# A change to a kernel

A Trainium2 kernel in raw Bass. Each change is traced through the code before it is run; then its result is given, and at the end why.

## The inputs

From the reference program:

~~~python
kernel_name = 'mk_adj_preln_d1_adj_r2_a1c786'
_drawn_inputs = setup_inputs
def setup_inputs(seed: int=0):
    np.random.seed(seed)
    _w = jnp.asarray
    def _rec_inputs():
        import jax
        import jax.numpy as jnp
        _gk = jax.random.key(seed)
        x = -0.0005207 + 1.001 * jax.random.normal(jax.random.fold_in(_gk, 1), (8, 1024, 64), jnp.float32)
        _a = jax.random.bernoulli(jax.random.fold_in(_gk, 2), 0.0078125, (8, 1024, 1024))
        adj = _a.astype(jnp.int32)
        return (x, adj)
    x, adj = _rec_inputs()
    def _L0_gnn_setup():
        import jax, jax.numpy as jnp
        import numpy as np
        B, M, D, H, NBT = (128, 128, 64, 8, 5)
        NEG_SLOPE = 0.2
        key = jax.random.key(seed)
        ks = jax.random.split(key, 10)
        s = 1.0 / np.sqrt(D)
        sp = 1.0 / np.sqrt(D * H)
        return {'atom_embeddings': jax.random.normal(ks[0], (B, M, D), dtype=jnp.float32), 'edges': jax.random.randint(ks[1], (B, M, M), 0, NBT, dtype=jnp.int32), 'Wq': jax.random.normal(ks[2], (D, D * H), dtype=jnp.float32) * s, 'bq': jnp.zeros((D * H,), dtype=jnp.float32), 'Wk': jax.random.normal(ks[3], (D, D * H), dtype=jnp.float32) * s, 'bk': jnp.zeros((D * H,), dtype=jnp.float32), 'Wv': jax.random.normal(ks[4], (D, D * H), dtype=jnp.float32) * s, 'bv': jnp.zeros((D * H,), dtype=jnp.float32), 'edge_bias': jax.random.normal(ks[5], (NBT, H), dtype=jnp.float32) * 0.1, 'Wp': jax.random.normal(ks[6], (D * H, D), dtype=jnp.float32) * sp, 'bp': jnp.zeros((D,), dtype=jnp.float32)}
    _L0_gnn_all = _L0_gnn_setup()
    _L0_gnn_in = {k: v for k, v in _L0_gnn_all.items() if k in ('Wq', 'bq', 'Wk', 'bk', 'Wv', 'bv', 'edge_bias', 'Wp', 'bp')}
    del _L0_gnn_all
    return {'x': x, 'adj': adj, 'L0_gnn_Wq': _L0_gnn_in['Wq'], 'L0_gnn_bq': _L0_gnn_in['bq'], 'L0_gnn_Wk': _L0_gnn_in['Wk'], 'L0_gnn_bk': _L0_gnn_in['bk'], 'L0_gnn_Wv': _L0_gnn_in['Wv'], 'L0_gnn_bv': _L0_gnn_in['bv'], 'L0_gnn_edge_bias': _L0_gnn_in['edge_bias'], 'L0_gnn_Wp': _L0_gnn_in['Wp'], 'L0_gnn_bp': _L0_gnn_in['bp']}
def setup_inputs(seed=0):
    import zlib
    import numpy as np
    out = dict(_drawn_inputs(seed))
    spreads = {'L0_gnn_bq': (0.0, 0.8),
     'L0_gnn_bk': (0.0, 0.8),
     'L0_gnn_bv': (0.0, 0.1),
     'L0_gnn_bp': (0.0, 0.1)}
    factors = {'L0_gnn_edge_bias': 6.929}
    for name, (base, spread) in spreads.items():
        noise = np.random.default_rng([zlib.crc32(name.encode()), seed]).standard_normal(out[name].shape)
        drawn = base * np.exp(spread * noise) if base else spread * noise
        out[name] = jnp.asarray(drawn.astype(out[name].dtype))
    for name, factor in factors.items():
        out[name] = (out[name] * factor).astype(out[name].dtype)
    return out
~~~

## The kernel

This version passes the check below. Parts that the changes do not touch are left out, as marked.

~~~python
from contextlib import ExitStack
import concourse.bass as bass
from concourse import mybir
ALU = mybir.AluOpType
ACT = mybir.ActivationFunctionType
AX_X = mybir.AxisListType.X
F32 = mybir.dt.float32
F32R = mybir.dt.float32r
BF16 = mybir.dt.bfloat16
I32 = mybir.dt.int32
P = 128
NEG = -(2.0 ** 100)
LEAST = -3.0e38
EPS = 1e-5
def preln_graph_attention(nc, x, adj, Wq, bq, Wk, bk, Wv, bv, edge_bias, Wp, bp, out):
    B, M, D = x.shape
    H = edge_bias.shape[1]
    assert (D, H, M % (8 * P)) == (64, 8, 0) and M == 1024
    TILES = B * M // P
    TPG = M // P
# ... lines 21 to 29 stand in the diff
    adj_tiles = adj.rearrange("b (t p) n -> (b t) p n", p=P)
    with ExitStack() as ctx:
        def sb(name, shape, dt=F32):
# ... lines 33 to 44 stand in the diff
        out_const = sb("out_const", [P, D])
# ... lines 46 to 68 stand in the diff
                         for i in range(3))
        bq_col, bk_col, bv_col, bqk = (temp[:, 2816 + 4 * i:2820 + 4 * i] for i in range(4))
        bp_row = temp[0:1, 2832:2896]
        eb_row = temp[0:1, 2896:2904].rearrange("p (c a) -> p a c", a=2)
        ones = temp[:, 2944:3072]
        wp_bv = temp[:, 3072:3328].rearrange("p (c d) -> p c d", c=PAIRS)
        head_const = temp[:, 3328:3336]
        h_doubled = temp[:, 4096:6144].rearrange("p (s t a d) -> p s t a d", s=4, t=MT, a=2)
        row_sum = temp[:, 3392:3456]
        row_var = temp[:, 3456:3520]
        row_std = temp[:, 3520:3584]
        row_rstd = temp[:, 3584:3648]
        u_parts = sb("u_parts", [P, H], F32R)
        bank = [ctx.enter_context(nc.psum_tensor(f"bank{i}", [P, 1024 if i < 2 else 512], F32)) for i in range(6)]
        score_banks = bank[0:2]
        turn_banks = bank[2:4]
        o_bank = bank[4]
        misc = bank[5]
# ... lines 87 to 90 left out
        ones_ready = sem("ones_ready")
# ... lines 92 to 94 left out
        h_ready = sem("h_ready")
# ... lines 96 to 100 left out
        folded = sem("folded")
        h_doubled_ready = sem("h_doubled_ready")
        h_turned = sem("h_turned")
        h_hi = sem("h_hi")
# ... lines 105 to 110 stand in the diff
        v_copied = sem("v_copied")
        q_products = sem("q_products")
        q_hi = sem("q_hi")
# ... lines 114 to 130 stand in the diff
        out_products = sem("out_products")
        res_ready = sem("res_ready")
# ... lines 133 to 140 stand in the diff
            for i in range(2):
                sp.dma_start(x_all[:, 32 * i:32 * i + 32, :], x_tiles[:, 32 * i:32 * i + 32, :]).then_inc(x_in[i], 16)
            for dst, src in ((wq_in, Wq), (wk_in, Wk), (wv_in, Wv),
                             (wp_in, Wp.rearrange("(c p) d -> p c d", p=P))):
                sp.dma_start(dst, src).then_inc(weights_in, 16)
            for dst, src in ((bq_col, bq), (bk_col, bk), (bv_col, bv)):
                with nc.allow_non_contiguous_dma(reason="three vectors of 512"):
                    sp.dma_start(dst, src.rearrange("(c p) -> p c", p=P)).then_inc(weights_in, 16)
            sp.dma_start(bp_row, bp.rearrange("(a d) -> a d", a=1)).then_inc(weights_in, 16)
            sp.dma_start(temp[0:1, 2896:2904], edge_bias[1:2, :]).then_inc(weights_in, 16)
# ... lines 151 to 174 stand in the diff
        def _(pool):
            nc.gpsimd.memset(ident[:, :], 0.0).then_inc(ident_zero, 1)
            pool.wait_ge(ident_zero, 1)
# ... lines 178 to 184 stand in the diff
                pool.nop(nofuse=True)
                nc.gpsimd.tensor_scalar(masks[:, t, :], adj_in[:, t % 2, :], 1.0, 0.0, ALU.min, ALU.max)\
                    .then_inc(clamped, 1)
                pool.wait_ge(clamped, k + 1)
# ... lines 189 to 198 stand in the diff
                    pool.wait_ge(h_turned, k - 3)
# ... lines 200 to 215 stand in the diff
            pe.wait_ge(ident_ready, 1)
            for src, dst, c0 in ((wq_in, turn_banks[0], 0), (wk_in, turn_banks[0], 256), (wv_in, turn_banks[1], 0)):
                for c in range(PAIRS):
                    last = pe.transpose(dst[:, c0 + D * c:c0 + D * c + D], src[:, P * c:P * c + P], ident[0:D, 0:D])
            last.then_inc(w_turned, 1)
            pe.wait_ge(wT_ready, 3)
            pe.wait_ge(ones_ready, 1)
            pe.wait_ge(bias_products, PAIRS + 1)
            for a in range(2):
                rows = slice(D * a, D * a + D)
                first, second = score_banks[a][:, 0:512], score_banks[a][:, 512:1024]
# ... lines 227 to 234 left out
                last = pe.matmul(sums, ones[0:1, :], eb_row[:, a, :], start=False, stop=True)
            last.then_inc(fold_ready, 1)
# ... lines 237 to 239 left out
            pe.matmul(turn_banks[0][:, 0:D], ones[0:1, :], bp_row, start=False, stop=True).then_inc(fold_ready, 1)
            pe.wait_ge(h_ready, 2)
            pe.wait_ge(folded, 6)
            def turn_h(k):
                if k >= 4:
                    pe.wait_ge(h_lo, k - 3)
                pe.wait_ge(h_doubled_ready, 2 * k + 2)
                dst = score_banks[k % 4 // 2][:, 512 * (k % 2):512 * (k % 2) + 512]
                for t in range(MT):
                    last = pe.transpose(dst[:, P * t:P * t + P],
                                        h_doubled[:, k % 4, t].rearrange("p a d -> p (a d)"), ident[:, :])
                last.then_inc(h_turned, 1)
            def beta_block(k):
# ... lines 253 to 345 stand in the diff
                t = slice(32 * i, 32 * i + 32)
                act.wait_ge(ln_step, 2 * i + 2)
                nc.scalar.activation(x_sq[:, t, :], x_all[:, t, :], ACT.Square).then_inc(squares_ready, 1)
            act.wait_ge(ln_step, 5)
# ... lines 350 to 352 left out
            u_hi = u_parts[0:D, :].rearrange("p (c a) -> p a c", a=2)
            for a in range(2):
                nc.scalar.activation(g_hi[:, a], score_banks[a][0:D, 0:256].rearrange("p (c d) -> p c d", d=D),
                                     ACT.Copy, scale=QSCALE).then_inc(hi_weights, 1)
                nc.scalar.activation(u_hi[:, a], score_banks[a][0:D, 256:260], ACT.Copy, scale=QSCALE)\
# ... lines 358 to 420 stand in the diff
                t = slice(32 * i, 32 * i + 32)
                dve.wait_ge(x_in[i], 16)
                nc.vector.tensor_reduce(row_sum[:, t], x_all[:, t, :], AX_X, ALU.add).then_inc(ln_step, 1)
                dve.wait_ge(ln_step, 2 * i + 1)
                nc.vector.scalar_tensor_tensor(x_all[:, t, :], row_sum[:, t].unsqueeze(2).to_broadcast([P, 32, D]),
                                               -1.0 / D, x_all[:, t, :], ALU.mult, ALU.add).then_inc(ln_step, 1)
            dve.wait_ge(squares_ready, 2)
            nc.vector.tensor_reduce(row_sum, x_sq, AX_X, ALU.add).then_inc(bias_products, 1)
            dve.wait_ge(weights_in, 16 * 9)
            dve.wait_ge(bias_products, 1)
            nc.vector.tensor_scalar(row_var, row_sum, 1.0 / D, EPS, ALU.mult, ALU.add).then_inc(ln_step, 1)
# ... lines 432 to 436 left out
            for dst, src in ((wqT, turn_banks[0][:, 0:256]), (wkT, turn_banks[0][:, 256:512]),
                             (wvT, turn_banks[1][:, 0:256])):
                nc.vector.tensor_copy(dst, src.rearrange("p (c d) -> p c d", d=D)).then_inc(wT_ready, 1)
            dve.wait_ge(std_ready, 1)
            nc.vector.reciprocal(row_rstd, row_std).then_inc(ln_step, 1)
            dve.wait_ge(ln_step, 6)
            for i in range(2):
                t = slice(32 * i, 32 * i + 32)
                nc.vector.scalar_tensor_tensor(h_rows[:, t, :], x_all[:, t, :], 0.0,
                                               row_rstd[:, t].unsqueeze(2).to_broadcast([P, 32, D]),
                                               ALU.max, ALU.mult).then_inc(h_ready, 1)
# ... lines 448 to 452 left out
            for a in range(2):
                rows = slice(D * a, D * a + D)
                first, second = score_banks[a][:, 0:512], score_banks[a][:, 512:1024]
                nc.vector.scalar_tensor_tensor(g_lo[:, a], first[0:D, 0:256].rearrange("p (c d) -> p c d", d=D),
                                               QSCALE, g_hi[:, a].bitcast(F32), ALU.mult, ALU.subtract)
                nc.vector.scalar_tensor_tensor(u_lo[:, a], first[0:D, 256:260], QSCALE, u_hi[:, a].bitcast(F32),
                                               ALU.mult, ALU.subtract).then_inc(folded, 1)
                nc.vector.tensor_copy(vp[rows, :, :], second[rows, 0:256].rearrange("p (c d) -> p c d", d=D))
                nc.vector.tensor_scalar(q_bias[rows, :], second[rows, 256:260], QSCALE, None, ALU.mult)\
                    .then_inc(folded, 1)
                nc.vector.tensor_copy(head_const.rearrange("p (c a) -> p a c", a=2)[:, a],
                                      (o_bank, misc)[a][:, 0:PAIRS])
# ... lines 465 to 471 stand in the diff
            for k in range(2 * B):
                last = nc.vector.tensor_tensor(beta[:, 32 * k:32 * k + 32].rearrange("p (h t) -> p h t", h=H),
# ... lines 474 to 551 stand in the diff
    import numpy as _np
    import concourse.bacc as _bacc
    from concourse import mybir as _mybir
# ... lines 555 to 557 left out
    for name in _INS:
        a = _np.ascontiguousarray(inputs[name])
        arrays[f"in_{name}_dram"] = a
        args.append(nc.dram_tensor(f"in_{name}_dram", a.shape, _mybir.dt.from_np(a.dtype), kind="ExternalInput").ap())
    shape = tuple(inputs["x"].shape)
# ... lines 563 to 566 left out
~~~

## The check

Each version is built for the chip and then run in the instruction-level simulator with its race detector on. The run must end, and the outputs must be finite and agree with the reference within bounds. A version can fail by a data race, a semaphore race, a deadlock, NaN or inf, wrong values, a read of memory that it has not written, or a refusal by the build. The simulator fills memory that was never written with NaN and refuses most reads of bytes that still belong to an earlier tile.

## Change 1, to the kernel above

~~~diff
--- before.py
+++ after.py
@@ -21,9 +21,12 @@
     MT = TPG // 2
     BLK = MT * P
     PAIRS = H // 2
-    GPB = 2 * H
-    LAG = 3
+    UNITS = 2 * H * MT
     QSCALE = 1.0 / 8.0
+    RELU, Y, TURN, EXP = 3, 4, 5, 6
+    PV, O_COPY, DEN, DEN_INV, ROWS, NORM, PAIR, PROJECT, FINAL = 15, 22, 21, 22, 23, 24, 25, 26, 27
+    QT = 5
+    K0 = 20
     x_tiles = x.rearrange("b (t p) d -> p (b t) d", p=P)
     x_blocks = x.rearrange("b (k t p) d -> (b k) p t d", p=P, t=MT)
     out_blocks = out.rearrange("b (k t p) d -> (b k) p t d", p=P, t=MT)
@@ -33,12 +36,12 @@
             return ctx.enter_context(nc.sbuf_tensor(name, shape, dt))
         def sem(name):
             return ctx.enter_context(nc.semaphore(name))
-        h_twice_hi = sb("h_twice_hi", [P, B * M], F32R)
-        h_twice_lo = sb("h_twice_lo", [P, B * M], F32R)
-        h_rows = sb("h_rows", [P, TILES, D])
-        v_ones = sb("v_ones", [P, TPG, D + 1])
-        beta = sb("beta", [P, 4 * TILES * 2])
-        beta_quarter = sb("beta_quarter", [P, 4 * TILES * 2])
+        h_twice_hi = sb("h_twice_hi", [P, 2 * M], F32R)
+        h_twice_lo = sb("h_twice_lo", [P, 2 * M], F32R)
+        v_next = sb("v_next", [P, TPG, D])
+        v_now = sb("v_now", [P, TPG, D])
+        ones_col = sb("ones_col", [P, 1])
+        beta = sb("beta", [P, B * UNITS])
         g_parts = sb("g_parts", [P, H * D], F32R)
         q_bias = sb("q_bias", [P, PAIRS])
         vp = sb("vp", [P, PAIRS, D])
@@ -46,23 +49,29 @@
         ident = sb("ident", [P, P])
         w = sb("w", [P, 8, M])
         r = sb("r", [P, 2, M])
-        pt = sb("pt", [P, 2, TPG, BLK])
+        pt = sb("pt", [P, 2, 2, TPG, BLK])
+        sum4 = sb("sum4", [P, TPG // 2, BLK])
+        sum2 = sb("sum2", [P, TPG // 4, BLK])
+        sum1 = sb("sum1", [P, 2, BLK])
         masks = sb("masks", [P, TPG, M], BF16)
         adj_in = sb("adj_in", [P, 2, M], I32)
-        qt = sb("qt", [P, 2, BLK], F32R)
-        o_copy = sb("o_copy", [D + 1, BLK])
-        o_norm = sb("o_norm", [P, MT, 2, D])
+        qt = sb("qt", [P, 2, 2, BLK], F32R)
+        o_copy = sb("o_copy", [P, BLK])
+        o_norm = sb("o_norm", [P, MT, 2 * D])
         o_turned = sb("o_turned", [P, PAIRS, BLK])
         x_res = sb("x_res", [P, 2, MT, D])
         out_rows = sb("out_rows", [P, 2, MT, D])
         wmax = sb("wmax", [P, 2, MT])
-        vmax = sb("vmax", [P, MT])
-        vmax_leaky = sb("vmax_leaky", [P, MT])
-        shift = sb("shift", [P, MT])
-        den_inv = sb("den_inv", [P, MT])
+        shift_neg = sb("shift_neg", [P, MT])
+        shift = sb("shift", [P, 2, MT])
+        den_inv = sb("den_inv", [P, MT * 2])
+        h_store = nc.dram_tensor("h_store", (P, TILES, D), F32, kind="Internal").ap()
+        hi_store = nc.dram_tensor("hi_store", (P, B * M), F32R, kind="Internal").ap()
+        lo_store = nc.dram_tensor("lo_store", (P, B * M), F32R, kind="Internal").ap()
         x_all = w[:, 0:4, :].rearrange("p s (t d) -> p (s t) d", d=D)
         x_sq = w[:, 4:8, :].rearrange("p s (t d) -> p (s t) d", d=D)
-        temp = pt[:, :, :, :].rearrange("p s t m -> p (s t m)")
+        temp = pt[:, :, :, :, :].rearrange("p s a t m -> p (s a t m)")
+        h_rows = temp[:, 8192:12288].rearrange("p (t d) -> p t d", d=D)
         wq_in, wk_in, wv_in = (temp[0:D, 512 * i:512 * i + 512] for i in range(3))
         wp_in = temp[:, 1536:1792].rearrange("p (c d) -> p c d", c=PAIRS)
         wqT, wkT, wvT = (temp[:, 2048 + 256 * i:2304 + 256 * i].rearrange("p (c d) -> p c d", c=PAIRS)
@@ -105,6 +114,10 @@
         h_lo = sem("h_lo")
         beta_products = sem("beta_products")
         beta_ready = sem("beta_ready")
+        h_stored = sem("h_stored")
+        parts_stored = [sem(f"parts_stored{i}") for i in range(4)]
+        parts_in = sem("parts_in")
+        v_in = sem("v_in")
         adj_landed = [sem(f"adj_landed{i}") for i in range(2)]
         clamped = sem("clamped")
         masks_ready = sem("masks_ready")
@@ -114,17 +127,19 @@
         q_lo = sem("q_lo")
         scores_ready = sem("scores_ready")
         scores_taken = sem("scores_taken")
-        vmax_ready = sem("vmax_ready")
-        leaky_ready = sem("leaky_ready")
+        neg_ready = sem("neg_ready")
         shift_ready = sem("shift_ready")
         relu_ready = sem("relu_ready")
         y_ready = sem("y_ready")
         y_turned = sem("y_turned")
         probs_ready = sem("probs_ready")
+        pair_sums = sem("pair_sums")
+        key_sums = sem("key_sums")
         pv_done = sem("pv_done")
         o_copied = sem("o_copied")
+        den_products = sem("den_products")
+        den_ready = sem("den_ready")
         o_rows = sem("o_rows")
-        den_ready = sem("den_ready")
         o_normed = sem("o_normed")
         pair_turned = sem("pair_turned")
         pair_copied = sem("pair_copied")
@@ -133,8 +148,10 @@
         out_ready = sem("out_ready")
         x_res_in = [sem(f"x_res_in{i}") for i in range(2)]
         out_done = [sem(f"out_done{i}") for i in range(2)]
-        def graph_of(b, g):
-            return (b, g) if g < GPB else ((b + 1) % B, g - GPB)
+        def graph_of(b, k):
+            return (b, k) if k < UNITS else ((b + 1) % B, k - UNITS)
+        def later(count, least=1):
+            return not isinstance(count, int) or count >= least
         block = ctx.enter_context(nc.Block())
         @block.sync
         def _(sp):
@@ -151,24 +168,56 @@
             for half in range(2):
                 sp.dma_start(x_res[:, half], x_blocks[half]).then_inc(x_res_in[half], 16)
             def load_adj(b, src_b, t):
-                k = TPG * b + t
-                if not isinstance(k, int) or k >= 2:
-                    sp.wait_ge(masks_ready, k - 1)
+                i = TPG * b + t
+                if later(i, 2):
+                    sp.wait_ge(masks_ready, i - 1)
                 sp.dma_start(adj_in[:, t % 2, :], adj_tiles[bass.ds(TPG * src_b + t, 1)].rearrange("a p n -> (a p) n"))\
                     .then_inc(adj_landed[t % 2], 16)
-            for t in range(TPG):
+            def load_parts(slot, src_b):
+                for dst, src in ((h_twice_hi, hi_store), (h_twice_lo, lo_store)):
+                    sp.dma_start(dst[:, bass.ds(M * slot, M)], src[:, bass.ds(M * src_b, M)]).then_inc(parts_in, 16)
+            def load_v(src_b):
+                sp.dma_start(v_next[:, :, :], h_store[:, bass.ds(TPG * src_b, TPG), :]).then_inc(v_in, 16)
+            for t in range(2):
+                load_adj(0, 0, t)
+            sp.wait_ge(h_ready, 2)
+            sp.dma_start(h_store, h_rows).then_inc(h_stored, 16)
+            for k in range(2 * B):
+                sp.wait_ge(h_lo, k + 1)
+                sp.dma_start(hi_store[:, BLK * k:BLK * k + BLK], h_twice_hi[:, BLK * (k % 4):BLK * (k % 4) + BLK])\
+                    .then_inc(parts_stored[k % 4], 16)
+                sp.dma_start(lo_store[:, BLK * k:BLK * k + BLK], h_twice_lo[:, BLK * (k % 4):BLK * (k % 4) + BLK])\
+                    .then_inc(parts_stored[k % 4], 16)
+            sp.wait_ge(h_stored, 16)
+            load_v(0)
+            for i in range(4):
+                sp.wait_ge(parts_stored[i], 32 * 2 * B // 4)
+            sp.wait_ge(beta_products, 2 * B)
+            load_parts(0, 0)
+            for t in range(2, TPG):
                 load_adj(0, 0, t)
             with sp.Fori(0, B) as b:
                 nxt = (b + 1) % B
                 for half in range(2):
-                    for t in range(MT * half, MT * half + MT):
-                        load_adj(b + 1, nxt, t)
+                    load_adj(b + 1, nxt, MT * half)
+                    load_adj(b + 1, nxt, MT * half + 1)
+                    if half == 0:
+                        sp.wait_ge(scores_ready, UNITS * b + 1)
+                        load_parts(nxt % 2, nxt)
+                        sp.wait_ge(v_copied, b + 1)
+                        load_v(nxt)
+                        load_adj(b + 1, nxt, 2)
+                        load_adj(b + 1, nxt, 3)
                     sp.wait_ge(out_ready, 2 * b + half + 1)
                     sp.dma_start(out_blocks[bass.ds(2 * b + half, 1)].rearrange("a p t d -> p (a t) d"),
                                  out_rows[:, half]).then_inc(out_done[half], 16)
                     sp.wait_ge(out_done[half], 16 * b + 16)
                     sp.dma_start(x_res[:, half], x_blocks[bass.ds(2 * nxt + half, 1)]
                                  .rearrange("a p t d -> p (a t) d")).then_inc(x_res_in[half], 16)
+                    if half == 0:
+                        continue
+                    load_adj(b + 1, nxt, 6)
+                    load_adj(b + 1, nxt, 7)
             for half in range(2):
                 sp.wait_ge(x_res_in[half], 16 * (B + 1))
         @block.gpsimd
@@ -178,7 +227,7 @@
             nc.gpsimd.affine_select(out=ident[:, :], in_=ident[:, :], compare_op=ALU.not_equal, fill=1.0, base=0,
                                     pattern=[[-1, P]], channel_multiplier=1).then_inc(ident_ready, 1)
             nc.gpsimd.memset(ones, 1.0).then_inc(ones_ready, 1)
-            nc.gpsimd.memset(v_ones[:, :, D:D + 1], 1.0).then_inc(ones_ready, 1)
+            nc.gpsimd.memset(ones_col[:, :], 1.0).then_inc(ones_ready, 1)
             def make_mask(b, t):
                 k = TPG * b + t
                 pool.wait_ge(adj_landed[t % 2], 16 * (MT * b + t // 2 + 1))
@@ -189,10 +238,20 @@
                 pool.nop(nofuse=True)
                 nc.gpsimd.tensor_scalar(masks[:, t, :], masks[:, t, :], -1.0, -NEG, ALU.add, ALU.mult)\
                     .then_inc(masks_ready, 1)
-            def copy_v(src_b):
-                nc.gpsimd.tensor_copy(v_ones[:, :, 0:D], h_rows[:, bass.ds(TPG * src_b, TPG), :]).then_inc(v_copied, 1)
-            for t in range(TPG):
-                make_mask(0, t)
+            def copy_v(b):
+                pool.wait_ge(v_in, 16 * b + 16)
+                nc.gpsimd.tensor_copy(v_now[:, :, :], v_next[:, :, :]).then_inc(v_copied, 1)
+            def sum_keys(b, p, a):
+                i = 2 * (PAIRS * 2 * b + p) + a
+                probs = pt[:, p % 2, a, :, :]
+                pool.wait_ge(probs_ready, 2 * MT * i + 2 * MT)
+                nc.gpsimd.tensor_tensor(sum4[:, :, :], probs[:, 0:4, :], probs[:, 4:8, :], ALU.add).then_inc(pair_sums, 1)
+                pool.wait_ge(pair_sums, 2 * i + 1)
+                nc.gpsimd.tensor_tensor(sum2[:, :, :], sum4[:, 0:2, :], sum4[:, 2:4, :], ALU.add).then_inc(pair_sums, 1)
+                if later(i, 2):
+                    pool.wait_ge(den_products, i // 2 if isinstance(i, int) else PAIRS * 2 * b + p)
+                pool.wait_ge(pair_sums, 2 * i + 2)
+                nc.gpsimd.tensor_tensor(sum1[:, a, :], sum2[:, 0, :], sum2[:, 1, :], ALU.add).then_inc(key_sums, 1)
             for k in range(2 * B):
                 pool.wait_ge(h_ready, k // B + 1)
                 if k >= 4:
@@ -200,16 +259,22 @@
                 for a in range(2):
                     nc.gpsimd.tensor_copy(h_doubled[:, k % 4, :, a, :], h_rows[:, MT * k:MT * k + MT, :])\
                         .then_inc(h_doubled_ready, 1)
+            for t in range(TPG):
+                make_mask(0, t)
             copy_v(0)
             with pool.Fori(0, B) as b:
-                pool.wait_ge(scores_taken, 64 * b + 32)
-                for t in range(MT):
-                    make_mask(b + 1, t)
-                pool.wait_ge(scores_taken, 64 * b + 64)
+                for p in range(2 * PAIRS):
+                    sum_keys(b, p, 0)
+                    if p in (4, 5):
+                        pool.wait_ge(scores_taken, UNITS * b + UNITS // 2)
+                        make_mask(b + 1, 2 * (p - 4))
+                        make_mask(b + 1, 2 * (p - 4) + 1)
+                    sum_keys(b, p, 1)
+                pool.wait_ge(scores_taken, UNITS * b + UNITS)
                 for t in range(MT, TPG):
                     make_mask(b + 1, t)
-                pool.wait_ge(pv_done, GPB * b + GPB)
-                copy_v((b + 1) % B)
+                pool.wait_ge(pv_done, 2 * PAIRS * (b + 1))
+                copy_v(b + 1)
         @block.tensor
         def _(pe):
             pe.wait_ge(weights_in, 16 * 9)
@@ -253,93 +318,115 @@
                 pe.wait_ge(h_lo, k + 1)
                 for t in range(MT * k, MT * k + MT):
                     dst = turn_banks[1][:, H * t:H * t + H]
-                    pe.matmul(dst, h_twice_hi[:, P * t:P * t + P], u_parts[:, :], start=True, stop=False)
-                    last = pe.matmul(dst, h_twice_lo[:, P * t:P * t + P], u_parts[:, :], start=False, stop=True)
+                    rows = slice(P * (t % 16), P * (t % 16) + P)
+                    pe.matmul(dst, h_twice_hi[:, rows], u_parts[:, :], start=True, stop=False)
+                    last = pe.matmul(dst, h_twice_lo[:, rows], u_parts[:, :], start=False, stop=True)
                 last.then_inc(beta_products, 1)
             for k in range(2 * B + 2):
                 if k < 2 * B:
                     turn_h(k)
                 if k >= 2:
                     beta_block(k - 2)
-            pe.wait_ge(beta_ready, 2 * B + 1)
-            def scores(b, g, mt):
-                u = 4 * (GPB * b + g) + mt
-                gb, gg = graph_of(b, g)
-                pe.wait_ge(q_lo, GPB * b + g + 1)
-                if not isinstance(u, int) or u >= 2:
+            pe.wait_ge(beta_ready, 2 * B)
+            def scores(b, k):
+                u = UNITS * b + k
+                gb, kk = graph_of(b, k)
+                p, a, mt = kk // 8, kk // MT % 2, kk % MT
+                if kk == 0:
+                    pe.wait_ge(parts_in, 32 * (b + k // UNITS) + 32)
+                if kk % MT == 0:
+                    pe.wait_ge(q_lo, 4 * PAIRS * b + k // MT + 1)
+                if later(u, 2):
                     pe.wait_ge(scores_taken, u - 1)
                 for j in range(2):
-                    dst = score_banks[mt % 2][:, 512 * j:512 * j + 512]
-                    stat = qt[:, g % 2, P * mt:P * mt + P]
-                    pe.matmul(dst, stat, h_twice_hi[:, bass.ds(M * gb + 512 * j, 512)], start=True, stop=False)
-                    last = pe.matmul(dst, stat, h_twice_lo[:, bass.ds(M * gb + 512 * j, 512)], start=False, stop=True)
+                    dst = score_banks[k % 2][:, 512 * j:512 * j + 512]
+                    stat = qt[:, p % 2, a, P * mt:P * mt + P]
+                    keys = bass.ds(M * (gb % 2) + 512 * j, 512)
+                    pe.matmul(dst, stat, h_twice_hi[:, keys], start=True, stop=False)
+                    last = pe.matmul(dst, stat, h_twice_lo[:, keys], start=False, stop=True)
                 last.then_inc(scores_ready, 1)
-            def project_q(b, g):
-                gb, gg = graph_of(b, g)
-                half, c = gg // H, gg % H // 2
-                for n, part in enumerate((h_twice_hi, h_twice_lo)):
+            def project_q(b, k):
+                gb, kk = graph_of(b, k)
+                half, c = kk // (UNITS // 2), kk // 8 % PAIRS
+                if kk == 0:
+                    pe.wait_ge(parts_in, 32 * (b + k // UNITS) + 32)
+                for i, part in enumerate((h_twice_hi, h_twice_lo)):
                     last = pe.matmul(misc[:, :], g_parts[:, P * c:P * c + P],
-                                     part[:, bass.ds(M * gb + BLK * half, BLK)], start=(n == 0), stop=(n == 1))
+                                     part[:, bass.ds(M * (gb % 2) + BLK * half, BLK)], start=(i == 0), stop=(i == 1))
                 last.then_inc(q_products, 1)
-            def step(b, g, mt):
-                n = GPB * b + g
-                scores(b, g + (mt == MT - 1), (mt + 1) % MT)
-                if g >= 1:
-                    u = 4 * (n - 1) + mt
-                    pe.wait_ge(y_ready, u + 1)
-                    for j in range(2):
-                        if not isinstance(u, int) or u >= 1:
-                            pe.wait_ge(probs_ready, 2 * (u - 1) + j + 1)
-                        for t in range(MT):
-                            last = pe.transpose(turn_banks[j][:, P * t:P * t + P],
-                                                w[:, 4 * ((g - 1) % 2) + mt, P * (MT * j + t):P * (MT * j + t) + P],
-                                                ident[:, :])
-                        last.then_inc(y_turned, 1)
-                if g >= 2 and mt >= 1:
-                    if mt == 1:
-                        pe.wait_ge(probs_ready, 8 * (n - 2) + 8)
-                        if not isinstance(n, int) or n >= 3:
-                            pe.wait_ge(o_copied, n - 2)
-                        if g % GPB == 2:
-                            pe.wait_ge(v_copied, b + (g == GPB + 2) + 1)
-                    for t in ((0, 1), (2, 3, 4), (5, 6, 7))[mt - 1]:
-                        last = pe.matmul(o_bank[0:D + 1, :], v_ones[:, t, :], pt[:, g % 2, t, :],
-                                         start=(t == 0), stop=(t == TPG - 1))
-                    if mt == MT - 1:
+            def turn_y(b, k):
+                u = UNITS * b + k
+                pe.wait_ge(y_ready, u + 1)
+                for j in range(2):
+                    if later(u, 1):
+                        pe.wait_ge(probs_ready, 2 * (u - 1) + j + 1)
+                    for t in range(MT):
+                        last = pe.transpose(turn_banks[j][:, P * t:P * t + P],
+                                            w[:, k % 8, P * (MT * j + t):P * (MT * j + t) + P], ident[:, :])
+                    last.then_inc(y_turned, 1)
+            def step(b, k):
+                pairs = 2 * PAIRS * b
+                scores(b, k + 1)
+                if k >= TURN:
+                    turn_y(b, k - TURN)
+                since = k - PV
+                if since >= 0 and since % 8 < 7:
+                    p, s = since // 8, since % 8
+                    if s == 0:
+                        pe.wait_ge(probs_ready, 16 * (pairs + p) + 16)
+                        if later(pairs + p, 1):
+                            pe.wait_ge(o_copied, pairs + p)
+                        if p % (2 * PAIRS) == 0:
+                            pe.wait_ge(v_copied, b + p // (2 * PAIRS) + 1)
+                    for t in ((0, 1) if s == 0 else (s + 1,)):
+                        for a in range(2):
+                            last = pe.matmul(o_bank[D * a:D * a + D, :], v_now[:, t, :], pt[:, p % 2, a, t, :],
+                                             start=(t == 0), stop=(t == TPG - 1))
+                    if s == 6:
                         last.then_inc(pv_done, 1)
-                if g >= LAG and mt == 0:
-                    pe.wait_ge(o_copied, n - 2)
-                    pe.wait_ge(q_lo, n + 1 if g % 2 else n + 2)
+                if k >= PAIR and (k - PAIR) % 8 == 0:
+                    pe.wait_ge(o_normed, pairs + (k - PAIR) // 8 + 1)
                     for t in range(MT):
-                        last = pe.transpose(misc[:, (D + 1) * t:(D + 1) * t + D + 1], o_copy[:, P * t:P * t + P],
-                                            ident[0:D + 1, 0:D + 1])
-                    last.then_inc(o_rows, 1)
-                if g % 2 == 1 and mt == 1:
-                    if g >= LAG:
-                        pe.wait_ge(o_normed, n - 2)
-                    project_q(b, g + 1)
-                if g % 2 == 0 and g >= LAG and mt == 1:
-                    pe.wait_ge(o_normed, n - 2)
-                    for t in range(MT):
-                        last = pe.transpose(misc[:, P * t:P * t + P], o_norm[:, t, :, :].rearrange("p a d -> p (a d)"),
-                                            ident[:, :])
+                        last = pe.transpose(misc[:, P * t:P * t + P], o_norm[:, t, :], ident[:, :])
                     last.then_inc(pair_turned, 1)
-                if g in (GPB // 2 + 2, GPB + 2) and mt == 2:
-                    pe.wait_ge(pair_copied, H * b + (g - 2) // 2)
+                if k >= PROJECT and (k - PROJECT) % 32 == 24:
+                    pe.wait_ge(pair_copied, pairs + (k - PROJECT) // 8 + 1)
                     for t in range(MT):
                         for c in range(PAIRS):
                             last = pe.matmul(misc[:, D * t:D * t + D], o_turned[:, c, P * t:P * t + P], vp[:, c, :],
                                              start=(c == 0), stop=(c == PAIRS - 1))
                     last.then_inc(out_products, 1)
+                if (k + QT) % 8 == 0:
+                    done = (k + QT) // 8 - 4
+                    if k - PAIR >= 0:
+                        pe.wait_ge(pair_copied, pairs + done + 1)
+                    if k - PROJECT >= 24:
+                        pe.wait_ge(out_ready, 2 * b + (k - PROJECT + 8) // 32)
+                    project_q(b, k + QT)
+                if k >= DEN and (k - DEN) % 8 == 0:
+                    p = (k - DEN) // 8
+                    pe.wait_ge(key_sums, 2 * (pairs + p) + 2)
+                    pe.wait_ge(q_lo, 2 * (pairs + (k + QT) // 8) + 2)
+                    for t in range(MT):
+                        for a in range(2):
+                            last = pe.matmul(misc[:, 2 * t + a:2 * t + a + 1], sum1[:, a, P * t:P * t + P], ones_col[:, :],
+                                             start=True, stop=True)
+                    last.then_inc(den_products, 1)
+                if k >= ROWS and (k - ROWS) % 8 == 0:
+                    p = (k - ROWS) // 8
+                    pe.wait_ge(o_copied, pairs + p + 1)
+                    pe.wait_ge(den_ready, pairs + p + 1)
+                    for t in range(MT):
+                        last = pe.transpose(misc[:, P * t:P * t + P], o_copy[:, P * t:P * t + P], ident[:, :])
+                    last.then_inc(o_rows, 1)
+            pe.wait_ge(parts_in, 32)
             project_q(0, 0)
-            scores(0, 0, 0)
-            for g in range(LAG):
-                for mt in range(MT):
-                    step(0, g, mt)
+            scores(0, 0)
+            for k in range(K0):
+                step(0, k)
             with pe.Fori(0, B) as b:
-                for g in range(LAG, LAG + GPB):
-                    for mt in range(MT):
-                        step(b, g, mt)
+                for k in range(K0, K0 + UNITS):
+                    step(b, k)
         @block.scalar
         def _(act):
             for i in range(2):
@@ -358,63 +445,66 @@
                     .then_inc(hi_weights, 1)
             for k in range(2 * B):
                 act.wait_ge(h_turned, k + 1)
-                nc.scalar.activation(h_twice_hi[:, BLK * k:BLK * k + BLK],
+                if k >= 4:
+                    act.wait_ge(parts_stored[k % 4], 32 * (k // 4))
+                    act.wait_ge(beta_products, k - 3)
+                nc.scalar.activation(h_twice_hi[:, BLK * (k % 4):BLK * (k % 4) + BLK],
                                      score_banks[k % 4 // 2][:, 512 * (k % 2):512 * (k % 2) + 512], ACT.Copy)\
                     .then_inc(h_hi, 1)
-            def q_hi_part(b, g, a):
-                n = GPB * b + g
-                gb, gg = graph_of(b, g)
-                c = gg % H // 2
-                act.wait_ge(q_products, (GPB // 2) * b + g // 2 + 1)
-                if not isinstance(n, int) or n >= 2:
-                    act.wait_ge(scores_ready, 4 * (n - 2 + a) + 4)
-                rows = slice(D * a, D * a + D)
-                nc.scalar.activation(qt[0:D, a, :], misc[rows, :], ACT.Identity, bias=q_bias[rows, c:c + 1])\
-                    .then_inc(q_hi, 1)
-            def step(b, g, mt):
-                n = GPB * b + g
-                if g >= 1:
-                    u = 4 * (n - 1) + mt
-                    gb, gg = graph_of(b, g - 1)
-                    if not isinstance(u, int) or u >= 2:
-                        act.wait_ge(y_ready, u - 1)
-                    act.wait_ge(scores_taken, u + 1)
-                    nc.scalar.activation(r[:, mt % 2, :], w[:, 4 * ((g - 1) % 2) + mt, :], ACT.Relu,
-                                         bias=beta[:, bass.ds(4 * (GPB * gb + gg) + mt, 1)], scale=4.0)\
-                        .then_inc(relu_ready, 1)
-                ge, me = (g - 1, mt - 1) if mt else (g - 2, MT - 1)
-                if ge >= 0:
-                    ne = GPB * b + ge
-                    u = 4 * ne + me
-                    if me == 0 and (not isinstance(ne, int) or ne >= 2):
-                        act.wait_ge(pv_done, ne - 1)
-                    for j in range(2):
-                        act.wait_ge(y_turned, 2 * u + j + 1)
-                        nc.scalar.activation(pt[:, ge % 2, MT * j:MT * j + MT, P * me:P * me + P],
-                                             turn_banks[j][:, :].rearrange("p (t m) -> p t m", t=MT),
-                                             ACT.Exp, scale=0.8).then_inc(probs_ready, 1)
-                if g % 2 == 1 and mt in (1, 3):
-                    q_hi_part(b, g + 1, mt // 2)
-                if g >= LAG and mt == 0:
-                    act.wait_ge(pv_done, n - 2)
-                    if not isinstance(n, int) or n >= 4:
-                        act.wait_ge(o_rows, n - 3)
-                    nc.scalar.activation(o_copy[:, :], o_bank[0:D + 1, :], ACT.Copy).then_inc(o_copied, 1)
-                if g % 2 == 0 and g >= LAG and mt == 1:
-                    c = (g - 4) // 2 % PAIRS
-                    act.wait_ge(pair_turned, (GPB // 2) * b + (g - 2) // 2)
-                    nc.scalar.activation(o_turned[:, c, :], misc[:, :], ACT.Copy).then_inc(pair_copied, 1)
-            for a in range(2):
-                if a == 0:
-                    act.wait_ge(folded, 6)
-                q_hi_part(0, 0, a)
-            for g in range(LAG):
-                for mt in range(MT):
-                    step(0, g, mt)
+            def q_hi_parts(b, k):
+                gb, kk = graph_of(b, k)
+                c = kk // 8 % PAIRS
+                act.wait_ge(q_products, 2 * PAIRS * b + k // 8 + 1)
+                for a in range(2):
+                    rows = slice(D * a, D * a + D)
+                    nc.scalar.activation(qt[0:D, kk // 8 % 2, a, :], misc[rows, :], ACT.Identity,
+                                         bias=q_bias[rows, c:c + 1]).then_inc(q_hi, 1)
+            def relu(b, k):
+                u = UNITS * b + k
+                gb, kk = graph_of(b, k)
+                if later(u, 2):
+                    act.wait_ge(y_ready, u - 1)
+                act.wait_ge(scores_taken, u + 1)
+                nc.scalar.activation(r[:, k % 2, :], w[:, k % 8, :], ACT.Relu,
+                                     bias=beta[:, bass.ds(UNITS * gb + kk, 1)], scale=4.0).then_inc(relu_ready, 1)
+            def exp(b, k):
+                u = UNITS * b + k
+                p, a, mt = k // 8, k // MT % 2, k % MT
+                if k % 8 == 0 and later(2 * PAIRS * b + p, 2):
+                    act.wait_ge(pv_done, 2 * PAIRS * b + p - 1)
+                    act.wait_ge(key_sums, 2 * (2 * PAIRS * b + p - 1))
+                for j in range(2):
+                    act.wait_ge(y_turned, 2 * u + j + 1)
+                    nc.scalar.activation(pt[:, p % 2, a, MT * j:MT * j + MT, P * mt:P * mt + P],
+                                         turn_banks[j][:, :].rearrange("p (t m) -> p t m", t=MT),
+                                         ACT.Exp, scale=0.8).then_inc(probs_ready, 1)
+            def step(b, k):
+                pairs = 2 * PAIRS * b
+                if k >= RELU:
+                    relu(b, k - RELU)
+                if k >= EXP:
+                    exp(b, k - EXP)
+                if (k - 1 + QT) % 8 == 0:
+                    q_hi_parts(b, k - 1 + QT)
+                if k >= O_COPY and (k - O_COPY) % 8 == 0:
+                    p = (k - O_COPY) // 8
+                    act.wait_ge(pv_done, pairs + p + 1)
+                    if later(pairs + p, 1):
+                        act.wait_ge(o_rows, pairs + p)
+                    nc.scalar.activation(o_copy[:, :], o_bank[:, :], ACT.Copy).then_inc(o_copied, 1)
+                if k >= PAIR and (k - PAIR) % 8 == 0:
+                    p = (k - PAIR) // 8
+                    act.wait_ge(pair_turned, pairs + p + 1)
+                    if p % PAIRS == 0 and later(2 * b + p // PAIRS, 1):
+                        act.wait_ge(out_products, 2 * b + p // PAIRS)
+                    nc.scalar.activation(o_turned[:, p % PAIRS, :], misc[:, :], ACT.Copy).then_inc(pair_copied, 1)
+            act.wait_ge(folded, 6)
+            q_hi_parts(0, 0)
+            for k in range(K0):
+                step(0, k)
             with act.Fori(0, B) as b:
-                for g in range(LAG, LAG + GPB):
-                    for mt in range(MT):
-                        step(b, g, mt)
+                for k in range(K0, K0 + UNITS):
+                    step(b, k)
         @block.vector
         def _(dve):
             for i in range(2):
@@ -465,7 +555,7 @@
             nc.vector.tensor_copy(out_const[:, :], turn_banks[0][:, 0:D]).then_inc(folded, 2)
             for k in range(2 * B):
                 dve.wait_ge(h_hi, k + 1)
-                cols = slice(BLK * k, BLK * k + BLK)
+                cols = slice(BLK * (k % 4), BLK * (k % 4) + BLK)
                 nc.vector.tensor_tensor(h_twice_lo[:, cols], score_banks[k % 4 // 2][:, 512 * (k % 2):512 * (k % 2) + 512],
                                         h_twice_hi[:, cols].bitcast(F32), ALU.subtract).then_inc(h_lo, 1)
             dve.wait_ge(beta_products, 2 * B)
@@ -474,78 +564,84 @@
                                                turn_banks[1][:, 32 * k:32 * k + 32].rearrange("p (t h) -> p h t", h=H),
                                                head_const.unsqueeze(2).to_broadcast([P, H, MT]), ALU.add)
                 last.then_inc(beta_ready, 1)
-            dve.wait_ge(beta_ready, 2 * B)
-            nc.vector.tensor_scalar(beta_quarter[:, :], beta[:, :], 0.25, None, ALU.mult).then_inc(beta_ready, 1)
-            def q_lo_part(b, g, a):
-                gb, gg = graph_of(b, g)
-                c = gg % H // 2
-                rows = slice(D * a, D * a + D)
-                dve.wait_ge(q_hi, GPB * b + g + a + 1)
-                nc.vector.scalar_tensor_tensor(qt[D:P, a, :], misc[rows, :], q_bias[rows, c:c + 1],
-                                               qt[0:D, a, :].bitcast(F32), ALU.add, ALU.subtract).then_inc(q_lo, 1)
-            def step(b, g, mt):
-                n = GPB * b + g
-                u = 4 * n + mt
-                gb, gg = graph_of(b, g)
-                half = gg // H
-                if gg % H == 0:
-                    dve.wait_ge(masks_ready, TPG * (b + g // GPB) + MT * half + mt + 1)
-                if not isinstance(n, int) or n >= 2:
+            def q_lo_parts(b, k):
+                gb, kk = graph_of(b, k)
+                c = kk // 8 % PAIRS
+                for a in range(2):
+                    rows = slice(D * a, D * a + D)
+                    dve.wait_ge(q_hi, 2 * (2 * PAIRS * b + k // 8) + a + 1)
+                    nc.vector.scalar_tensor_tensor(qt[D:P, kk // 8 % 2, a, :], misc[rows, :], q_bias[rows, c:c + 1],
+                                                   qt[0:D, kk // 8 % 2, a, :].bitcast(F32), ALU.add, ALU.subtract)\
+                        .then_inc(q_lo, 1)
+            def take_scores(b, k):
+                u = UNITS * b + k
+                gb, kk = graph_of(b, k)
+                t = MT * (kk // (UNITS // 2)) + kk % MT
+                if kk % (UNITS // 2) < MT:
+                    dve.wait_ge(masks_ready, TPG * (b + k // UNITS) + t + 1)
+                if later(u, 8):
                     dve.wait_ge(y_turned, 2 * (u - 8) + 2)
                 dve.wait_ge(scores_ready, u + 1)
                 dve.nop(nofuse=True)
-                nc.vector.tensor_tensor_reduce(w[:, 4 * (g % 2) + mt, :], score_banks[mt % 2][:, :],
-                                               masks[:, MT * half + mt, :], 0.25, LEAST, ALU.add, ALU.max,
-                                               wmax[:, g % 2, mt:mt + 1]).then_inc(scores_taken, 1)
-                if g >= 1:
-                    gb, gg = graph_of(b, g - 1)
-                    if mt == 0:
-                        cols = bass.ds(4 * (GPB * gb + gg), MT)
-                        dve.wait_ge(scores_taken, 4 * n)
-                        nc.vector.scalar_tensor_tensor(vmax[:, :], wmax[:, (g - 1) % 2, :], 4.0, beta[:, cols],
-                                                       ALU.mult, ALU.add).then_inc(vmax_ready, 1)
-                        dve.wait_ge(vmax_ready, n)
-                        nc.vector.scalar_tensor_tensor(vmax_leaky[:, :], vmax[:, :], 5.0, vmax[:, :],
-                                                       ALU.mult, ALU.max).then_inc(leaky_ready, 1)
-                        dve.wait_ge(leaky_ready, n)
-                        if not isinstance(n, int) or n >= 2:
-                            dve.wait_ge(y_ready, 4 * (n - 1))
-                        nc.vector.scalar_tensor_tensor(shift[:, :], vmax_leaky[:, :], -0.25, beta_quarter[:, cols],
-                                                       ALU.mult, ALU.add).then_inc(shift_ready, 1)
+                nc.vector.tensor_tensor_reduce(w[:, k % 8, :], score_banks[k % 2][:, :], masks[:, t, :], 0.25, LEAST,
+                                               ALU.add, ALU.max, wmax[:, k // MT % 2, k % MT:k % MT + 1])\
+                    .then_inc(scores_taken, 1)
+            def step(b, k):
+                pairs = 2 * PAIRS * b
+                g = k // MT - 1
+                n = UNITS // MT * b + g
+                if k % MT == 0 and k >= MT:
+                    gb, kk = graph_of(b, k - MT)
+                    dve.wait_ge(scores_taken, MT * n + MT)
+                    if later(n, 1):
                         dve.wait_ge(shift_ready, n)
-                    dve.wait_ge(relu_ready, 4 * (n - 1) + mt + 1)
-                    y = w[:, 4 * ((g - 1) % 2) + mt, :]
-                    nc.vector.scalar_tensor_tensor(y, y, shift[:, mt:mt + 1], r[:, mt % 2, :], ALU.add, ALU.add)\
-                        .then_inc(y_ready, 1)
-                if g >= LAG and mt == 0:
-                    rows = misc[:, 0:(D + 1) * MT].rearrange("p (t d) -> p t d", t=MT)
-                    dve.wait_ge(o_rows, n - 2)
-                    nc.vector.reciprocal(den_inv[:, :].unsqueeze(2), rows[:, :, D:D + 1]).then_inc(den_ready, 1)
-                    dve.wait_ge(den_ready, n - 2)
-                    nc.vector.tensor_tensor(o_norm[:, :, (g - LAG) % 2, :], rows[:, :, 0:D],
-                                            den_inv[:, :].unsqueeze(2).to_broadcast([P, MT, D]), ALU.mult)\
+                    nc.vector.scalar_tensor_tensor(shift_neg[:, :], wmax[:, g % 2, :], -5.0,
+                                                   beta[:, bass.ds(UNITS * gb + kk, MT)], ALU.mult, ALU.subtract)\
+                        .then_inc(neg_ready, 1)
+                take_scores(b, k)
+                if k % MT == 0 and k >= MT:
+                    dve.wait_ge(neg_ready, n + 1)
+                    nc.vector.scalar_tensor_tensor(shift[:, g % 2, :], wmax[:, g % 2, :], -1.0, shift_neg[:, :],
+                                                   ALU.mult, ALU.min).then_inc(shift_ready, 1)
+                if k >= Y:
+                    ky = k - Y
+                    dve.wait_ge(relu_ready, UNITS * b + ky + 1)
+                    if ky % MT == 0:
+                        dve.wait_ge(shift_ready, n + 1)
+                    y = w[:, ky % 8, :]
+                    nc.vector.scalar_tensor_tensor(y, y, shift[:, ky // MT % 2, ky % MT:ky % MT + 1], r[:, ky % 2, :],
+                                                   ALU.add, ALU.add).then_inc(y_ready, 1)
+                if (k - 1 + QT) % 8 == 0:
+                    q_lo_parts(b, k - 1 + QT)
+                if k >= DEN_INV and (k - DEN_INV) % 8 == 0:
+                    dve.wait_ge(den_products, pairs + (k - DEN_INV) // 8 + 1)
+                    nc.vector.reciprocal(den_inv[:, :], misc[:, 0:2 * MT]).then_inc(den_ready, 1)
+                if k >= NORM and (k - NORM) % 8 == 0:
+                    p = (k - NORM) // 8
+                    dve.wait_ge(den_ready, pairs + p + 1)
+                    dve.wait_ge(o_rows, pairs + p + 1)
+                    nc.vector.tensor_tensor(o_norm[:, :, :].rearrange("p t (a d) -> p (t a) d", a=2),
+                                            misc[:, :].rearrange("p (i d) -> p i d", d=D),
+                                            den_inv[:, :].unsqueeze(2).to_broadcast([P, 2 * MT, D]), ALU.mult)\
                         .then_inc(o_normed, 1)
-                if g % 2 == 1 and mt in (1, 3):
-                    q_lo_part(b, g + 1, mt // 2)
-                if g in (GPB // 2 + 2, GPB + 2) and mt == 3:
-                    half = g // GPB
+                if k >= FINAL - 2 and (k - FINAL + 2) % 32 == 24:
+                    half = (k - FINAL + 2) // 32
                     dve.wait_ge(x_res_in[half], 16 * b + 16)
                     nc.vector.tensor_tensor(x_res[:, half], x_res[:, half],
                                             out_const[:, :].unsqueeze(1).to_broadcast([P, MT, D]), ALU.add)\
                         .then_inc(res_ready, 1)
+                if k >= FINAL and (k - FINAL) % 32 == 24:
+                    half = (k - FINAL) // 32
                     dve.wait_ge(res_ready, 2 * b + half + 1)
                     dve.wait_ge(out_products, 2 * b + half + 1)
                     nc.vector.tensor_tensor(out_rows[:, half], misc[:, 0:D * MT].rearrange("p (t d) -> p t d", t=MT),
                                             x_res[:, half], ALU.add).then_inc(out_ready, 1)
-            for a in range(2):
-                q_lo_part(0, 0, a)
-            for g in range(LAG):
-                for mt in range(MT):
-                    step(0, g, mt)
+            q_lo_parts(0, 0)
+            for k in range(K0):
+                step(0, k)
             with dve.Fori(0, B) as b:
-                for g in range(LAG, LAG + GPB):
-                    for mt in range(MT):
-                        step(b, g, mt)
+                for k in range(K0, K0 + UNITS):
+                    step(b, k)
 _INS = ["x", "adj", "L0_gnn_Wq", "L0_gnn_bq", "L0_gnn_Wk", "L0_gnn_bk", "L0_gnn_Wv", "L0_gnn_bv",
         "L0_gnn_edge_bias", "L0_gnn_Wp", "L0_gnn_bp"]
 def kernel(**inputs):
~~~

### Trace

1. The hunks in order.
 - Constants: UNITS = 2*8*4 = 64, step offsets, QT = 5, K0 = 20.
 - Buffers: h_twice_hi/lo shrink to [P, 2048]; v_next, v_now, ones_col, sum4/2/1, shift pairs; pt doubles; qt gains a pair slot; three DRAM stores; h_rows becomes temp[8192:12288].
 - Semaphores: h_stored, parts_stored[4], parts_in, v_in, neg_ready, pair_sums, key_sums, den_products.
 - sync: stores, load_parts, load_v, adj order.
 - gpsimd: ones_col, copy_v, sum_keys, masks after h_doubled.
 - PE, ACT, DVE: unit steps, PV by pairs, denominators through sum1 and ones_col.

2. Space per partition, in bytes. h_twice 2×8192 = 16384; v_next and v_now 2×2048 = 4096; beta 512×4 = 2048; g_parts 2048; w 32768; r 8192; pt 2·2·8·512·4 = 65536; sum4 8192, sum2 4096, sum1 4096; masks 16384; adj_in 8192; qt 8192; o_copy 2048; o_norm 2048; o_turned 8192; x_res and out_rows 2048 each; vp 1024; ident 512; out_const 256. The sum is about 198400, plus small tiles (g_lo and u_lo are views or small). The usable limit is near 208 KiB = 212992, so more than 5 KiB remains. temp has 16384 columns; h_rows at 8192 to 12288 clears h_doubled at 4096 to 6144.

3. Setup overwrites. pt is first written by exp at k = 6. Do h_rows, h_doubled, wp_bv or head_const still have readers? exp follows q_products, parts_in and scores. load_parts(0,0) waits beta_products 2B = 16, so all turns are done and h_doubled is consumed. The h_store DMA is waited by h_stored before load_v(0). head_const is read by the beta additions; PE waits beta_ready 16 before project_q. These close.

4. h_twice slots in setup. ACT for k ≥ 4 writes slot k % 4 after parts_stored[k%4] ≥ 32*(k//4) and beta_products ≥ k−3. For k = 4 that is 32 and 1: block 0 stored twice and read. DVE's lo write waits h_hi k+1, which follows ACT's waits. The SP stores wait h_lo k+1, after both parts. beta_block(k) uses rows t % 16, with t = 4k..4k+3, matching slot k%4. PE order: turn_h(k) waits h_lo k−3, beta_block(k−2) waits h_lo k−1. At k = 4 turn_h(4) precedes beta_block(2); ACT k=4 needs beta_products 1, already issued at k = 2. No cycle. parts_stored[i] ends at 32·4 = 128 = 32*16//4. Two DMAs share the semaphore, but the waits are for the full total with no later increment in flight: the k+4 store needs h_lo k+5, which follows ACT's wait.

5. adj loads in setup. SP issues t = 0, 1, then t = 2.. only after beta_products 16. Pool makes masks after the h_doubled loop; that loop needs h_turned, independent of masks. The h_ready 2 wait on Pool's k//B + 1: k < 8 needs 1, rows 4k..4k+3 < 32, matching half. Pool's masks 0 and 1 run, then SP waits masks_ready 1 for t = 2. Good. DVE's x_all in w and h_rows in temp do not overlap.

6. load_parts in the loop. At b = 0, half 0: SP waits masks_ready for adj 4 then 5 of the next graph: load_adj(1,·,0): i = 8, waits masks_ready 7; then i = 9 waits 8. Then scores_ready ≥ 1, load_parts(1, 1). Slot 1 at setup held the blocks with k%4 = 2 and 3; all stored and read. At b = 1 slot 0 is reloaded after scores_ready 65. Scores unit 64 is graph 1's first, and PE is in order, so all graph 0 scores (0..63) completed; project_q of graph 0 is earlier too. parts_in: graph b+1 needs 32(b+1)+32. Can the count pass early? load_parts for b+1 is issued after scores_ready 64b+1, whose PE predecessor waited parts_in 32b+32; only one pair is in flight. For SP, load_parts(0,0) and the next pair are so ordered. Closed.

7. Does project_q(b, 64) run early enough? k + 5 = 64 at k = 59, waiting parts_in 64 at b = 0. SP's load_parts comes before out_ready waits, after masks_ready 8: no cycle. The prologue steps run k = 0..19, then the loop runs 20..83; k − b shift: at k = 59, b = 0. At k+QT = 88 > 83 never. graph_of(b, k≥64) gives index k−64. scores(b, k+1) at k = 83 is 84, fine. In the last iteration, graph 0 wraps ((b+1)%B = 0), slot 0; nxt % 2 at b = 7 is 0, and graph 7's slot is 1. Good.

8. v path. v_in 16b+16; SP load_v(nxt) waits v_copied b+1, so v_next is free. copy_v(b+1) waits pv_done 8(b+1): all PV of graph b. PE waits v_copied at p % 8 == 0: k = 15 gives p = 0; k = 79 gives p = 8, v_copied b+2. Pool at end of iteration waits pv_done 8b+8: PV of p = 7 ends at k = 15+56+6 = 77. Pool masks before it wait scores_taken 64b+64, at DVE step 63. Fine. PE at k=79 waits v_copied b+2; Pool needs sum_keys p = 0..7 done, with p = 7 needing probs and den_products 7 for p = 7. DEN for p=6 is at k = 69; fine.

9. Pool deadlock test. sum_keys(b,4,0), then scores_taken 64b+32 (DVE step 31): probs of p = 4 end at k = 45, later. masks 0..3 for b+1: make_mask needs adj. SP: load_adj t = 0, 1 early, then 2, 3 after scores_ready, v_copied b+1. load_adj 2: waits masks_ready 8b+8+1, mask 0, made at p=4. Mask 2 at p = 5. Then out_ready 2b+1: DVE FINAL half 0 at k = 51. adj t = 4, 5 wait masks 3, 4; after out. t = 6, 7 come after out_ready 2b+2, DVE k = 83 of iteration b. Masks 4..7 on Pool wait scores_taken 64b+64, then adj 6, 7 needs out_ready 2b+2. copy_v(b+1) comes after masks 6, 7 in Pool's queue. PE at k = 79 waits v_copied b+2, so needs Pool past mask 7. Mask 6 needs the adj load 6, which SP issues after out_ready 2b+2, from DVE step k = 83.

10. Is that a cycle? DVE at k = 83 needs out_products 2b+2, PE PROJECT at (k−26)%32 = 24: k = 50 and 82. PE's k = 82 follows its k = 79 wait for v_copied b+2. Chain: v_copied b+2 ← Pool mask 7 ← adj t=6 ← SP out_ready 2b+2 ← DVE 83 ← out_products ← PE 82 ← PE 79 ← v_copied b+2. Check the SP order: for half = 1, load_adj(4+0), load_adj(5), wait out_ready 2b+2, store, wait, x_res, then load_adj 6, 7. For half = 0 `continue` only skips 6, 7, while 2, 3 are issued earlier. Pool's `for t in range(MT, TPG): make_mask` precedes `copy_v(b + 1)` and mask 6 waits adj_landed[0] 16(4(b+1)+3+1), which only load 6 supplies.

11. Check of the PE index: `since = k - PV`, k = 79 gives 64, 64 % 8 = 0, p = 8, s = 0, `p % (2 * PAIRS) == 0`, wait v_copied b + 1 + 1. In iteration b = 0 this is v_copied ≥ 2, and copy_v(0) gave 1. The loop covers k to 83, so step 79 runs in iteration 0. PROJECT at 82: 82−26 = 56, 56 % 32 = 24, yes. At k = 50 the first half gives out_products 1. So out_products 2 lies after step 79 in PE's stream.

12. Any other supplier? out_ready 2 needs `out_products, 2 * b + half + 1` = 2, for half = (83−27)//32 = 1. The adj semaphore has no other increment. The cycle holds at b = 0.

13. The remaining places, briefly. project_q waits out_ready at k = 59 for 2b+1, from k = 51; fine. misc order DEN, ROWS, PAIR is chained by den_ready, o_rows, o_normed and pair_copied. sum1 reuse is held by den_products. No earlier failure shows.

14. Forecast: a certain hang in the first iteration, when PE stands at step 79, Pool at mask 6, SP at out_ready 2 and DVE short of step 83's wait. It depends on no schedule, and no race found precedes it.

Verdict before the run: it deadlocks (chance of passing: 4 in 100).

### Result

The version was refused by the build.

~~~text
ValueError: only gpsimd can initiate dmas that cast (dtypes that differ, or float32r to float32r), but attempted to cast in_=AP(tensor=SBTensorHandle(name='h_twice_hi', shape=VecI64([128, 2048]), dtype=dt.float32r, base_partition=0, manual_sbuf_range=None, manual_base_name=None, donated_from=None), offset=0, ap=[[2048, 128], [1, 512]], const_val=None, runtime_checks=(), dep_tracking_offset=None) to out=AP(tensor=DRamTensorHandle(name='hi_store', shape=VecI64([128, 8192]), dtype=dt.float32r, base_partition=0, manual_sbuf_range=None, manual_base_name=None, donated_from=None), offset=0, ap=[[8192, 128], [1, 512]], const_val=None, runtime_checks=(), dep_tracking_offset=None)
  line 660, in kernel: preln_graph_attention(nc, *args, out)
  line 156, in preln_graph_attention: @block.sync
  line 187, in _: sp.dma_start(hi_store[:, BLK * k:BLK * k + BLK], h_twice_hi[:, BLK * (k % 4):BLK * (k % 4) + BLK])\
~~~

## Trying a fix

The message says that a DMA from float32r to float32r counts as a cast, which only GPSIMD may issue. The change declares `hi_store` and `lo_store` as F32R, and SP copies `h_twice_hi` into the first; the named slice `[1, 512]` at offset 0 is the store of block 0. The `lo_store` copy and both copies in `load_parts` have the same slip. The bits are already rounded, so a repair needs a plain 4-byte copy: F32 stores and F32 views of the SBUF sides. Keeping SP leaves every wait as it is, where moving the copies to GPSIMD would add to Pool's queue. Behind the refusal stands the cycle of steps 9 to 12: loads 6 and 7 follow `out_ready` 2b+2. They have to come before that wait, as loads 2 and 3 do in the first half.

~~~diff
--- before.py
+++ after.py
@@ -67,6 +67,6 @@
         den_inv = sb("den_inv", [P, MT * 2])
         h_store = nc.dram_tensor("h_store", (P, TILES, D), F32, kind="Internal").ap()
-        hi_store = nc.dram_tensor("hi_store", (P, B * M), F32R, kind="Internal").ap()
-        lo_store = nc.dram_tensor("lo_store", (P, B * M), F32R, kind="Internal").ap()
+        hi_store = nc.dram_tensor("hi_store", (P, B * M), F32, kind="Internal").ap()
+        lo_store = nc.dram_tensor("lo_store", (P, B * M), F32, kind="Internal").ap()
         x_all = w[:, 0:4, :].rearrange("p s (t d) -> p (s t) d", d=D)
         x_sq = w[:, 4:8, :].rearrange("p s (t d) -> p (s t) d", d=D)
@@ -176,5 +176,6 @@
             def load_parts(slot, src_b):
                 for dst, src in ((h_twice_hi, hi_store), (h_twice_lo, lo_store)):
-                    sp.dma_start(dst[:, bass.ds(M * slot, M)], src[:, bass.ds(M * src_b, M)]).then_inc(parts_in, 16)
+                    sp.dma_start(dst[:, bass.ds(M * slot, M)].bitcast(F32), src[:, bass.ds(M * src_b, M)])\
+                        .then_inc(parts_in, 16)
             def load_v(src_b):
                 sp.dma_start(v_next[:, :, :], h_store[:, bass.ds(TPG * src_b, TPG), :]).then_inc(v_in, 16)
@@ -185,7 +186,9 @@
             for k in range(2 * B):
                 sp.wait_ge(h_lo, k + 1)
-                sp.dma_start(hi_store[:, BLK * k:BLK * k + BLK], h_twice_hi[:, BLK * (k % 4):BLK * (k % 4) + BLK])\
+                sp.dma_start(hi_store[:, BLK * k:BLK * k + BLK],
+                             h_twice_hi[:, BLK * (k % 4):BLK * (k % 4) + BLK].bitcast(F32))\
                     .then_inc(parts_stored[k % 4], 16)
-                sp.dma_start(lo_store[:, BLK * k:BLK * k + BLK], h_twice_lo[:, BLK * (k % 4):BLK * (k % 4) + BLK])\
+                sp.dma_start(lo_store[:, BLK * k:BLK * k + BLK],
+                             h_twice_lo[:, BLK * (k % 4):BLK * (k % 4) + BLK].bitcast(F32))\
                     .then_inc(parts_stored[k % 4], 16)
             sp.wait_ge(h_stored, 16)
@@ -207,6 +210,6 @@
                         sp.wait_ge(v_copied, b + 1)
                         load_v(nxt)
-                        load_adj(b + 1, nxt, 2)
-                        load_adj(b + 1, nxt, 3)
+                    load_adj(b + 1, nxt, MT * half + 2)
+                    load_adj(b + 1, nxt, MT * half + 3)
                     sp.wait_ge(out_ready, 2 * b + half + 1)
                     sp.dma_start(out_blocks[bass.ds(2 * b + half, 1)].rearrange("a p t d -> p (a t) d"),
@@ -215,8 +218,4 @@
                     sp.dma_start(x_res[:, half], x_blocks[bass.ds(2 * nxt + half, 1)]
                                  .rearrange("a p t d -> p (a t) d")).then_inc(x_res_in[half], 16)
-                    if half == 0:
-                        continue
-                    load_adj(b + 1, nxt, 6)
-                    load_adj(b + 1, nxt, 7)
             for half in range(2):
                 sp.wait_ge(x_res_in[half], 16 * (B + 1))
~~~

All four copies now have F32 on both sides. Loads 6 and 7 wait only for masks 4 and 5, which need `scores_taken` 64b+64 and the key sums of pair 7; DVE and Pool supply these before PE's step 79. `copy_v` then needs `pv_done` 8b+8 from step 77, so the cycle opens. The main risk is a build rule that wants float32r matmul operands written as float32r. Another is a left-out line that overfills SBUF. Chance of passing: 62 in 100.

The patched version passed the check.

The run confirms that the patched version builds and passes; it was not run on a chip. The patch cures the fault, and the spilling and reloading stay. Float32 views leave all 4-byte words unchanged. Neither the copies nor the reordered adjacency loads were tested alone, so the cycle is traced, not shown by a run. The reorder holds the second output store back behind nothing new: `out_ready` 2b+2 follows PE's step 79, which already needs `copy_v(b + 1)` and so loads 6 and 7.

## Why change 1 failed

The rule is about the dtypes of both sides and the issuing queue. The Trainium skill's DMA page gives the reason: a float32r source is read as float32, so a float32r destination always casts, and casting is tied to the GpSimd path. Before the change both parts of all graphs stayed in SBUF, written by compute engines and read by matmuls, so no DMA touched an `F32R` tile.

On a chip. The build refuses this version, so no program exists and nothing reaches a chip.

The trace in hindsight. No step checked whether the new copies are legal for the queue that issues them. Step 2 counted `h_twice_hi` in bytes. Steps 4 and 6 examined the ordering of the stores and of `load_parts`, and took each copy for a plain one.

Steps 10 to 12 followed a cycle that the printed lines support, but step 14 ranked it first. A refusal by the build comes before any hang. Step 13's "No earlier failure shows" was therefore false. The patched version opens the cycle as well, so no run showed the hang.

Step 6 also mislabels tiles: the first loads in the loop are `MT * half` with `half = 0`, tiles 0 and 1 of the next graph, not 4 and 5. The waits it gives, 7 and 8, are right for `i = 8` and `i = 9`.

Step 7's "At k+QT = 88 > 83 never" is false. The loop reaches `k = 83`, where `(k + QT) % 8 == 0` holds, so `project_q(b, 88)` runs there for the next graph, after a wait for `out_ready` 2b+2. That comes after step 79 in PE's stream, so the cycle is unaffected.

Step 9 is off by one in its own numbering of masks from 0: `load_adj` waits `masks_ready` `i - 1`, so tiles 4 and 5 wait for masks 2 and 3, not 3 and 4.

To carry over. When a change adds DMAs that spill or reload `F32R` tiles, check the dtypes of both sides against the issuing queue: dtypes that differ count as a cast, a float32r destination counts as one even from a float32r source, and only gpsimd may start it.
